# A change to a kernel

A Trainium2 kernel in raw Bass. Each change is traced through the code before it is run; then its result is given, and at the end why.

## The inputs

From the reference program:

~~~python
kernel_name = 'mk_perceiver_d1_seqx_r2_18a80c'
~~~

The reference program's inputs, by name, type and shape:

~~~text
x: float32 [4, 128, 512]
ctx_768: float32 [4, 2048, 384]
L0_xattn_Wq: float32 [512, 512]
L0_xattn_bq: float32 [512]
L0_xattn_Wk: float32 [384, 512]
L0_xattn_bk: float32 [512]
L0_xattn_Wv: float32 [384, 512]
L0_xattn_bv: float32 [512]
L0_attn_W_dq: float32 [512, 128]
L0_attn_W_uq: float32 [128, 512]
L0_attn_q_ln_g: float32 [128]
L0_attn_q_ln_b: float32 [128]
L0_attn_W_dkv: float32 [512, 128]
L0_attn_W_ukv: float32 [128, 1024]
L0_attn_kv_ln_g: float32 [128]
L0_attn_kv_ln_b: float32 [128]
L0_attn_W_o: float32 [512, 512]
L0_ffn_gate_w: float32 [16, 512]
L0_ffn_bias_e: float32 [16]
L0_ffn_up_w: float32 [16, 256, 512]
L0_ffn_down_w: float32 [16, 512, 256]
L0_ffn_shared_up: float32 [1024, 512]
L0_ffn_shared_down: float32 [512, 1024]
~~~

## The kernel

This version passes the check below. Parts that the changes do not touch are left out, as marked.

~~~python
from contextlib import ExitStack
import numpy as np
import concourse.bass as bass
from concourse import mybir
P = 128
F32 = mybir.dt.float32
F32R = mybir.dt.float32r
U8 = mybir.dt.uint8
ALU = mybir.AluOpType
ACT = mybir.ActivationFunctionType
AX = mybir.AxisListType
SHARED_BLOCKS = 4
def layer_program(nc, x, ctx_in, wq, wkT, wv, wd, wu, woT, experts, bq, bk, bv, gate, bias_e,
                  gammas_betas, out):
    NB, S, D = x.shape
    NKEY, TD = ctx_in.shape[1:]
    DC = D // P
    TC = TD // P
    CHUNK = 512
    KT = CHUNK // P
    NCH = NKEY // CHUNK
    G = NB * NCH
    HEADS = 16
    DH = D // HEADS
    ROWS = P // DH
    HT = HEADS // ROWS
    NX = experts.shape[0]
    NE = gate.shape[2]
    NSH = NX - NE
    IC = 2
    HALF = DC * IC * P
    T = NB * S
    GROUPS, PER, TOP_GROUPS, TOP_K, ROUTED_SCALE = 4, 4, 2, 4, 2.5
# ... lines 34 to 41 left out
    with ExitStack() as es:
        def sb(name, shape, dt=F32):
            return es.enter_context(nc.sbuf_tensor(name, shape, dt))
        def at(name, shape, offset, dt=F32):
            return nc.alloc_sbuf_tensor_at(name, shape, dt, offset=offset)
        def f32(ap):
            return ap.bitcast(F32)
        def sem(name):
            return es.enter_context(nc.semaphore(name))
        ident = sb("ident", [P, P])
# ... lines 52 to 54 left out
        earlier = sb("earlier", [P, NE, NE])
# ... lines 56 to 62 left out
        bias_s = sb("bias_s", [P, NE])
# ... lines 64 to 66 left out
        xT_h = sb("xT_h", [P, DC, T], F32R)
        xT_l = sb("xT_l", [P, DC, T], F32R)
        raw = sb("raw", [P, 2, 2 * HALF])
        uw_at = -(-nc.sbuf_base // 32) * 32
        sb("uw_space", [P, 4 * HALF])
        UW = at("UW", [P, 4 * HALF], uw_at, F32R)
        DW = sb("DW", [P, 4 * HALF], F32R)
# ... lines 74 to 92 left out
        hmax = sb("hmax", [P, NB, HEADS])
        hnb = sb("hnb", [P, NB, HEADS])
        hden = sb("hden", [P, NB, HEADS])
        hrd = sb("hrd", [P, NB, HEADS])
        wq_h, wq_l = UW[:, 0:2 * HALF], UW[:, 2 * HALF:4 * HALF]
# ... lines 98 to 108 stand in the diff
        d_w = [[DW[:, (2 * p + i) * HALF:(2 * p + i + 1) * HALF] for i in range(2)] for p in range(2)]
        start = -(-nc.sbuf_base // 32) * 32
        RING_B, CT_B, QK_B, S_B, WT_B = RING * KT * TD * 4, 4 * TC * CHUNK * 4, 2 * TC * T * 4, 2 * NKEY * 4, 2 * CHUNK * 4
        sb("arena", [P, (RING_B + CT_B + QK_B + S_B + WT_B) // 4])
        ring_at = start
        ct_at = ring_at + RING_B
        qk_at = ct_at + CT_B
        s_at = qk_at + QK_B
        wt_at = s_at + S_B
        ring = at("ring", [P, RING, KT, TD], ring_at)
        cT = at("cT", [P, 2, 2, TC, CHUNK], ct_at, F32R)
        qk_h = at("qk_h", [P, TC, T], qk_at, F32R)
        qk_l = at("qk_l", [P, TC, T], qk_at + TC * T * 4, F32R)
        sc = at("sc", [P, 2, NKEY], s_at)
        wT = at("wT", [P, 2, CHUNK], wt_at)
# ... lines 124 to 129 stand in the diff
        gl = at("gl", [P, 2, IC, T], ct_at + 8192, F32R)
        y = at("y", [P, NB, D], s_at)
        r_exp = at("r_exp", [P, NB, NE], qk_at)
        r_one = at("r_one", [P, NB, NE], qk_at + 256)
        r_sco = at("r_sco", [P, NB, NE], qk_at + 512)
        r_sc = at("r_sc", [P, NB, NE], qk_at + 768)
        r_pair = at("r_pair", [P, NB * GROUPS, 6], qk_at + 1024)
        r_gs = at("r_gs", [P, NB, GROUPS], qk_at + 1536)
        r_g1 = at("r_g1", [P, NB, GROUPS, GROUPS], qk_at + 1664)
        r_g2 = at("r_g2", [P, NB, GROUPS, GROUPS], qk_at + 1920)
        r_gr = at("r_gr", [P, NB, GROUPS], qk_at + 2176)
        r_gm = at("r_gm", [P, NB, GROUPS], qk_at + 2304)
        r_msk = at("r_msk", [P, NB, NE], qk_at + 2432)
        r_w = at("r_w", [P, NB, NE], qk_at + 2688)
        r_sum = at("r_sum", [P, NB], qk_at + 2944)
        cw = at("cw", [P, NB, NE], qk_at + 2976)
        cwT = at("cwT", [NE, T], qk_at + 3232)
        r_c1 = at("r_c1", [P, NB, NE, NE], s_at)
        r_c2 = at("r_c2", [P, NB, NE, NE], s_at + 4096)
        cw_dram = nc.dram_tensor("cw_dram", (NE, T), F32, kind="Internal").ap()
        bank = [es.enter_context(nc.psum_tensor(f"bank{i}", [P, 512], F32)) for i in range(8)]
        x_in, small_in = [sem(f"x_in{b}") for b in range(NB)], sem("small_in")
        raw_in = [sem("raw_in0"), sem("raw_in1")]
        ctx_at = [sem(f"ctx_in{i}") for i in range(RING)]
        consts = sem("consts")
        w_hi, w_lo, w_lo_pool = sem("w_hi"), sem("w_lo"), sem("w_lo_pool")
        LO_Q, LO_V, LO_D, LO_O = 1, 2, 3, 4
        u_hi, u_lo, d_hi, d_lo = sem("u_hi"), sem("u_lo"), sem("d_hi"), sem("d_lo")
        var_ok, rstd_ok, xn_ok, xT_mm, xhi_ok, xlo_ok = (sem(n) for n in ("var_ok", "rstd_ok", "xn_ok", "xT_mm", "xhi_ok", "xlo_ok"))
        small_ok, wu_in = sem("small_ok"), sem("wu_in")
        bv_ok = sem("bv_ok")
        q_mm, qhi_ok, qlo_ok, qk_mm, qkhi_ok, qklo_ok, c_mm, c_ok = (sem(n) for n in (
            "q_mm", "qhi_ok", "qlo_ok", "qk_mm", "qkhi_ok", "qklo_ok", "c_mm", "c_ok"))
        cT_mm, cThi_ok, cTlo_ok, s_mm, s_ok, xnb_ok, w_ok, wT_mm, wT_ok, o_mm, o_ok = (sem(n) for n in (
            "cT_mm", "cThi_ok", "cTlo_ok", "s_mm", "s_ok", "xnb_ok", "w_ok", "wT_mm", "wT_ok", "o_mm", "o_ok"))
        oT_mm, oThi_ok, oTlo_ok, att_mm, down_mm, var2_ok, rstd2_ok, cqn_ok, cqT_mm, cf_ok = (sem(n) for n in (
            "oT_mm", "oThi_ok", "oTlo_ok", "att_mm", "down_mm", "var2_ok", "rstd2_ok", "cqn_ok", "cqT_mm", "cf_ok"))
        qkv_mm, qkv_ok, hs_mm, hnb_ok, exp_ok, hrd_ok, hw_ok, hwT_mm, hwT_ok, a_mm, ahi_ok, alo_ok, wo_mm, x2_ok = (sem(n) for n in (
            "qkv_mm", "qkv_ok", "hs_mm", "hnb_ok", "exp_ok", "hrd_ok", "hw_ok", "hwT_mm", "hwT_ok", "a_mm", "ahi_ok", "alo_ok", "wo_mm", "x2_ok"))
        lg_mm, rexp_ok, cw_ok, cwT_mm, cwT_ok, cw_out = (sem(n) for n in ("lg_mm", "rexp_ok", "cw_ok", "cwT_mm", "cwT_ok", "cw_out"))
        cwb_in = [sem(f"cwb_in{i}") for i in range(4)]
        up_mm, relu_ok, sq_ok, g_ok, acc_mm, y_mm, y_ok, y_out = (sem(n) for n in (
            "up_mm", "relu_ok", "sq_ok", "g_ok", "acc_mm", "y_mm", "y_ok", "y_out"))
        dve_link, pool_link = sem("dve_link"), sem("pool_link")
# ... lines 174 to 176 left out
        def tok(b):
            return slice(b * S, (b + 1) * S)
        LAG = 5
        POST = NCH - 1 + LAG + 1
        U_STEP = POST + 4
        UNITS = NB * ROWS
        WO_STEP = U_STEP + ROWS - 1 + 3
# ... lines 184 to 189 stand in the diff
            return 0 if u % 2 and U_STEP + u > G else 6
        def batch_at(step, first):
            b, r = divmod(step - first, NCH)
            return b if r == 0 and 0 <= b < NB else None
        def unit_at(step, lag):
            u = step - U_STEP - lag
            return u if 0 <= u < UNITS else None
# ... lines 197 to 204 stand in the diff
            for b in range(NB):
                sp.dma_start(res[:, b, :], x[b]).then_inc(x_in[b], 16)
            sp.dma_start(raw[:, 0, :], wq[:, :, :].rearrange("p c n -> p (c n)")).then_inc(raw_in[0], 16)
            def load_chunk(g):
                b, c = divmod(g, NCH)
# ... lines 210 to 219 left out
            sp.dma_start(bias_s[:], bias_e.partition_broadcast(P)).then_inc(small_in, 16)
# ... lines 221 to 264 left out
        def _(pool):
# ... lines 266 to 286 left out
            nc.gpsimd.tensor_tensor(wk_l, raw[:, 1, 0:DC * TD], f32(wk_h), ALU.subtract).then_inc(w_lo_pool, 1)
            pool.wait_ge(xn_ok, NB)
            pool.wait_ge(small_in, 16 * NSMALL)
            nc.gpsimd.tensor_tensor(res[:], res[:], bv_s[:].unsqueeze(1).to_broadcast([P, NB, D]), ALU.add).then_inc(bv_ok, 1)
            for step in range(1, STEPS):
# ... lines 292 to 296 left out
                if (u := unit_at(step, 1)) is not None:
# ... lines 298 to 301 left out
                    nc.gpsimd.tensor_tensor(w3, w3, rd, ALU.mult).then_inc(hw_ok, 1)
# ... lines 303 to 305 left out
        def _(act_e):
            copy = nc.scalar.copy
            def item_hi(n, dst, cols):
                act_e.wait_ge(raw_in[n % 2], 16 * (n // 2 + 1))
                copy(dst, raw[:, n % 2, 0:cols]).then_inc(w_hi, 1)
            def up_hi(pair, p):
                act_e.wait_ge(raw_in[p], (pair + IN_SLOT[p] + 1) * 16)
                copy(u_w[p][0], raw[:, p, 0:HALF]).then_inc(u_hi, 1)
            def down_hi(e, p):
                copy(d_w[p][0], raw[:, p, HALF:2 * HALF]).then_inc(d_hi, 1)
            def rows_hi(n, b, src):
                act_e.wait_ge(xT_mm, n + 1)
                copy(xT_h[:, :, tok(b)], src[:, :].rearrange("p (c t) -> p c t", c=DC)).then_inc(xhi_ok, 1)
            def chunk_hi(g, t):
                act_e.wait_ge(cT_mm, TC * g + t + 1)
# ... lines 321 to 326 stand in the diff
            item_hi(W_K, wk_h, DC * TD)
            for t in range(TC):
                chunk_hi(0, t)
            act_e.wait_ge(small_in, 16 * NSMALL)
            for j in range(DC):
                act_e.wait_ge(q_mm, j + 1)
                nc.scalar.activation(qT_h[:, j, :], bank[4 + j][:], ACT.Identity, bias=bq_s[:, j:j + 1]).then_inc(qhi_ok, 1)
            for t in range(TC):
                act_e.wait_ge(qk_mm, t + 1)
                copy(qk_h[:, t, :], bank[4 + t][:]).then_inc(qkhi_ok, 1)
# ... lines 337 to 343 stand in the diff
                    if step < U_STEP:
                        chunk_hi(step, 2)
                g = step - LAG
                if 0 <= g < G:
                    act_e.wait_ge(wT_mm, g + 1)
                    if g >= 2:
                        act_e.wait_ge(o_mm, g - 1)
                    copy(wT[:, g % 2, :], bank[B_W][:]).then_inc(wT_ok, 1)
# ... lines 352 to 355 left out
                if step == 2:
                    item_hi(W_D, wd_h, HALF)
                if step == G + 1:
                    act_e.wait_ge(s_mm, G)
                    item_hi(W_O, wo_w[:, 0, :], DC * D)
                if (u := unit_at(step, 2)) is not None:
# ... lines 362 to 373 stand in the diff
                        copy(qk_s[:, i, :], bank[(B_S, B_POST)[i]][:]).then_inc(qkv_ok, 1)
                if (u := unit_at(step, 0)) is not None:
                    b, r = divmod(u, ROWS)
                    act_e.wait_ge(hnb_ok, u + 1)
                    if u >= 2:
                        act_e.wait_ge(hwT_mm, u - 1)
# ... lines 380 to 387 left out
                if (b := batch_at(step, POST + 2)) is not None:
                    act_e.wait_ge(cqT_mm, b + 1)
                    act_e.wait_ge(qkv_mm, 3 * b)
# ... lines 391 to 394 left out
                if (b := batch_at(step, POST + 3)) is not None:
                    act_e.wait_ge(qkv_mm, 3 * b + 3)
                    copy(v_s[:, b % 2, :], bank[B_S][:]).then_inc(qkv_ok, 1)
                if (b := batch_at(step, NCH)) is not None:
                    act_e.wait_ge(xnb_ok, b + 1)
                    for c in range(NCH):
# ... lines 401 to 423 stand in the diff
                    down_hi(e + 1, (e + 1) % 2)
            with act_e.Fori(0, PAIRS) as i:
                for p in range(2):
                    e = i * 2 + NSH + p
                    squares(e, p)
                    up_hi(i + NSH // 2 + 1, p)
                    act_e.wait_ge(acc_mm, e)
                    down_hi(e + 1, 1 - p)
            squares(NX - 2, 0)
            act_e.wait_ge(acc_mm, NX - 2)
# ... lines 434 to 436 left out
        def _(dve):
            V_ = nc.vector
            links = [0]
            def link(ins):
                links[0] += 1
                ins.then_inc(dve_link, 1)
                dve.wait_ge(dve_link, links[0])
            def item_lo(n, hi, lo, cols):
                dve.wait_ge(w_hi, n + 1)
                V_.tensor_tensor(lo, raw[:, n % 2, 0:cols], f32(hi), ALU.subtract).then_inc(w_lo, 1)
            def up_lo(e, p):
                dve.wait_ge(u_hi, e + 1)
                V_.tensor_tensor(u_w[p][1], raw[:, p, 0:HALF], f32(u_w[p][0]), ALU.subtract).then_inc(u_lo, 1)
            def down_lo(e, p):
                dve.wait_ge(d_hi, e + 1)
                V_.tensor_tensor(d_w[p][1], raw[:, p, HALF:2 * HALF], f32(d_w[p][0]), ALU.subtract).then_inc(d_lo, 1)
            def moments(n, b):
                link(V_.bn_stats(stats[:, n, :], res[:, b, :]))
                link(V_.bn_aggr(mv[:, n, :], stats[:, n, :]))
                V_.tensor_scalar(var[:, n:n + 1], mv[:, n, 1:2], EPS, None, ALU.add).then_inc(var_ok, 1)
            def normalise(n, b):
# ... lines 458 to 460 left out
                V_.tensor_scalar(xn[:, n % 2, :], res[:, b, :], mv[:, n, 0:1], rstd[:, n:n + 1],
                                 ALU.subtract, ALU.mult).then_inc(xn_ok, 1)
            def rows_lo(n, b, src):
                dve.wait_ge(xhi_ok, n + 1)
                V_.tensor_tensor(xT_l[:, :, tok(b)], src[:, :].rearrange("p (c t) -> p c t", c=DC),
                                 f32(xT_h[:, :, tok(b)]), ALU.subtract).then_inc(xlo_ok, 1)
            def mask_and_max(u):
# ... lines 468 to 470 left out
                link(V_.scalar_tensor_tensor(out=masked[:].rearrange("p (j k) -> p j k", j=HT), in0=s3, scalar=0.0,
                                             in1=upper[:].unsqueeze(1).to_broadcast([P, HT, P]), op0=ALU.is_equal, op1=ALU.max))
                link(V_.copy_predicated(bank[hs_bank(u)][:], masked[:], lowest[:, 0:1].to_broadcast([P, HT * P])))
                link(V_.tensor_reduce(out=hmax[:, b, r * HT:(r + 1) * HT], in_=s3, op=ALU.max, axis=AX.X))
                V_.tensor_scalar(hnb[:, b, r * HT:(r + 1) * HT], hmax[:, b, r * HT:(r + 1) * HT], -HSCALE, None,
                                 ALU.mult).then_inc(hnb_ok, 1)
            def inverse_sums(u):
# ... lines 478 to 483 stand in the diff
            for b in range(NB):
                normalise(b, b)
            dve.wait_ge(w_hi, W_Q + 1)
            V_.tensor_tensor(wq_l[:, HALF:2 * HALF], raw[:, 0, HALF:2 * HALF], f32(wq_h[:, HALF:2 * HALF]),
                             ALU.subtract).then_inc(w_lo, 1)
            for b in range(NB):
                rows_lo(b, b, bank[4 + b])
            def chunk_lo(g, t):
                dve.wait_ge(cThi_ok, TC * g + t + 1)
                V_.tensor_tensor(cT[:, g % 2, 1, t, :], bank[t_bank(g, t)][:], f32(cT[:, g % 2, 0, t, :]),
                                 ALU.subtract).then_inc(cTlo_ok, 1)
            dve.wait_ge(small_in, 16 * NSMALL)
            link(V_.tensor_copy(bk2[:, :, 0], bk_s[:]))
            V_.tensor_tensor(bk2[:, :, 1], bk_s[:], f32(bk2[:, :, 0]), ALU.subtract).then_inc(small_ok, 1)
            link(V_.tensor_copy(gate_h[:], gate_s[:]))
            V_.tensor_tensor(gate_l[:], gate_s[:], f32(gate_h[:]), ALU.subtract).then_inc(small_ok, 1)
            for t in range(TC):
                chunk_lo(0, t)
            for j in range(DC):
                dve.wait_ge(qhi_ok, j + 1)
                V_.scalar_tensor_tensor(out=qT_l[:, j, :], in0=bank[4 + j][:], scalar=bq_s[:, j:j + 1],
                                        in1=f32(qT_h[:, j, :]), op0=ALU.add, op1=ALU.subtract).then_inc(qlo_ok, 1)
            for t in range(TC):
                dve.wait_ge(qkhi_ok, t + 1)
                V_.tensor_tensor(qk_l[:, t, :], bank[4 + t][:], f32(qk_h[:, t, :]), ALU.subtract).then_inc(qklo_ok, 1)
            dve.wait_ge(c_mm, 1)
            V_.tensor_reduce(out=ccol[:], in_=bank[3][:, 0:2 * NB].rearrange("p (b i) -> p b i", b=NB),
                             op=ALU.add, axis=AX.X).then_inc(c_ok, 1)
            dve.wait_ge(c_ok, 1)
# ... lines 513 to 519 stand in the diff
                    if step < U_STEP:
                        chunk_lo(step, 2)
                if (b := batch_at(step, POST + 1)) is not None:
                    dve.wait_ge(att_mm, b + 1)
                    dve.wait_ge(bv_ok, 1)
                    link(V_.tensor_tensor(res[:, b, :], bank[B_POST][:], res[:, b, :], ALU.add))
# ... lines 526 to 535 left out
                if 0 <= g < G:
                    b, c = divmod(g, NCH)
                    dve.wait_ge(s_mm, g + 1)
                    if b >= 2:
                        dve.wait_ge(wT_mm, NCH * (b - 2) + c + 1)
                    V_.tensor_scalar(sc[:, b % 2, c * CHUNK:(c + 1) * CHUNK], bank[B_S][:], ccol[:, b:b + 1], None,
                                     ALU.add, ALU.max, accum_out=xmax[:, g:g + 1]).then_inc(s_ok, 1)
                    if c == NCH - 1:
                        dve.wait_ge(s_ok, g + 1)
                        link(V_.reduce_max(xm[:, b:b + 1], xmax[:, NCH * b:NCH * (b + 1)], AX.X))
                        V_.tensor_scalar(xnb[:, b:b + 1], xm[:, b:b + 1], -XSCALE, None, ALU.mult).then_inc(xnb_ok, 1)
                if U_STEP <= step < G:
                    chunk_lo(step, 2)
                if step == 1:
                    item_lo(W_V, wv_w[:, 0, :], wv_w[:, 1, :], TC * D)
                if step == 2:
                    item_lo(W_D, wd_h, wd_l, HALF)
                if step == G + 1:
                    item_lo(W_O, wo_w[:, 0, :], wo_w[:, 1, :], DC * D)
                if (b := batch_at(step, POST)) is not None:
# ... lines 556 to 562 stand in the diff
                        last = V_.bn_stats(stats2[:, b, i, :], bank[B_POST][:, i * P:(i + 1) * P])
                    link(last)
                    for i in range(2):
                        last = V_.bn_aggr(mv2[:, b, i, :], stats2[:, b, i, :])
                    link(last)
                    V_.tensor_scalar(var2[:, b, :], mv2[:, b, :, 1], EPS, None, ALU.add).then_inc(var2_ok, 1)
# ... lines 569 to 575 left out
                if (b := batch_at(step, POST - 1)) is not None:
                    dve.wait_ge(o_mm, NCH * (b + 1))
                    link(V_.reduce_sum(xsum[:, b:b + 1], xden[:, NCH * b:NCH * (b + 1)], AX.X))
                    link(V_.reciprocal(xrd[:, b:b + 1], xsum[:, b:b + 1]))
                    if b >= 1:
                        dve.wait_ge(oT_mm, b)
                    V_.tensor_scalar(onorm[:], bank[B_O][:, 0:TD], xrd[:, b:b + 1], None, ALU.mult).then_inc(o_ok, 1)
                if (b := batch_at(step, WO_STEP)) is not None:
                    dve.wait_ge(wo_mm, b + 1)
# ... lines 585 to 651 stand in the diff
                for p in range(2):
                    e = i * 2 + NSH + p
                    dve.wait_ge(acc_mm, e - 1)
                    gated(e, p, True)
                    up_lo(e + 2, p)
                    down_lo(e + 1, 1 - p)
            dve.wait_ge(acc_mm, NX - 3)
            gated(NX - 2, 0, True)
            down_lo(NX - 1, 1)
            dve.wait_ge(acc_mm, NX - 2)
            gated(NX - 1, 1, True)
            for b in range(NB):
                dve.wait_ge(y_mm, b + 1)
                V_.tensor_tensor(y[:, b, :], bank[B_ACC[b]][:], res[:, b, :], ALU.add).then_inc(y_ok, 1)
        @block.tensor
        def _(pe):
            mm = nc.tensor.matmul
            def split_mm(dst, a, b, start, stop):
                mm(dst, a[0], b[1], start=start, stop=False)
                mm(dst, a[0], b[0], start=False, stop=False)
                return mm(dst, a[1], b[0], start=False, stop=stop)
            def rows_T(n, dst):
                pe.wait_ge(xn_ok, n + 1)
                for c in range(DC):
                    last = nc.tensor.transpose(dst[:, c * P:(c + 1) * P], xn[:, n % 2, c * P:(c + 1) * P], ident[:])
                last.then_inc(xT_mm, 1)
# ... lines 678 to 696 left out
            pe.wait_ge(xlo_ok, NB)
# ... lines 698 to 710 left out
                    if c == DC - 1:
                        last.then_inc(qk_mm, 1)
            pe.wait_ge(small_ok, 2)
            for b in range(NB):
                for c in range(DC):
# ... lines 716 to 721 stand in the diff
                b, r = divmod(u, ROWS)
                rows = slice(r * DH, (r + 1) * DH)
                pe.wait_ge(qkv_ok, 3 * b + 2)
                before = [v for v in range(u) if hs_bank(v) == hs_bank(u)]
                if before:
                    pe.wait_ge(exp_ok, before[-1] + 1)
                elif u > 0:
                    pe.wait_ge(cTlo_ok, TC * G)
# ... lines 730 to 733 left out
            for step in range(1, STEPS):
# ... lines 735 to 743 left out
                if 0 <= g < G:
                    b, c = divmod(g, NCH)
                    pe.wait_ge(w_ok, g + 1)
                    if (u := unit_at(step, 3)) is not None:
                        pe.wait_ge(hwT_ok, u + 1)
# ... lines 749 to 771 left out
                if (u := unit_at(step, 2)) is not None:
                    pe.wait_ge(hw_ok, u + 1)
                    if step - LAG < G:
                        pe.wait_ge(wT_ok, step - LAG + 1)
                    elif u >= 1:
                        pe.wait_ge(hwT_ok, u)
# ... lines 778 to 780 left out
                if (b := batch_at(step, POST)) is not None:
                    pe.wait_ge(o_ok, b + 1)
                    if b >= 1:
                        pe.wait_ge(qkv_ok, 3 * b - 1)
# ... lines 785 to 787 left out
                if (b := batch_at(step, POST + 2)) is not None:
                    pe.wait_ge(w_lo, LO_D)
                    pe.wait_ge(xlo_ok, norm_no["middle", b] + 1)
# ... lines 791 to 795 left out
                if (b := batch_at(step, POST + 3)) is not None:
# ... lines 797 to 800 left out
                    else:
                        pe.wait_ge(x2_ok, b - 1)
                    for i in range(2):
                        for j in range(HT):
                            last = mm(bank[(B_S, B_POST)[i]][:, j * P:(j + 1) * P], wu_s[:, i * D + j * P:i * D + (j + 1) * P],
# ... lines 806 to 823 stand in the diff
                    unit_scores(u)
                g = step - LAG
                if 0 <= g < G:
                    b, c = divmod(g, NCH)
                    pe.wait_ge(wT_ok, g + 1)
                    if c == 0 and b >= 1:
                        pe.wait_ge(o_ok, b)
# ... lines 831 to 834 left out
                if (u := unit_at(step, 2)) is not None:
                    b, r = divmod(u, ROWS)
                    rows = slice(r * DH, (r + 1) * DH)
                    pe.wait_ge(hwT_ok, u + 1)
                    pe.wait_ge(qkv_ok, 3 * b + 3)
                    if r == 0 and b >= 1:
                        pe.wait_ge(alo_ok, b)
# ... lines 842 to 848 stand in the diff
                    pe.wait_ge(oTlo_ok, b + 1)
                    for t in range(TC):
                        last = split_mm(bank[B_POST][:], (oT_h[:, t * P:(t + 1) * P], oT_l[:, t * P:(t + 1) * P]),
                                        (wv_w[:, 0, t * D:(t + 1) * D], wv_w[:, 1, t * D:(t + 1) * D]), t == 0, t == TC - 1)
                    last.then_inc(att_mm, 1)
                if (b := batch_at(step, POST + 1)) is not None:
                    rows_T(norm_no["middle", b], bank[B_POST])
                if (b := batch_at(step, POST + 2)) is not None:
                    pe.wait_ge(cqn_ok, b + 1)
                    for i in range(2):
                        last = nc.tensor.transpose(bank[B_POST][:, i * P:(i + 1) * P], cqn[:, i * P:(i + 1) * P], ident[:])
                    last.then_inc(cqT_mm, 1)
# ... lines 861 to 911 stand in the diff
                for p in range(2):
                    e = i * 2 + NSH + p
                    up(e + 1, 1 - p)
                    down(e, p)
            up(NX - 1, 1)
            down(NX - 2, 0)
            down(NX - 1, 1, final=True)
def kernel(**inputs):
# ... lines 920 to 922 left out
    D = a["x"].shape[2]
# ... lines 924 to 959 left out
~~~

## The check

Each version is built for the chip and then run in the instruction-level simulator with its race detector on. The run must end, and the outputs must be finite and agree with the reference within bounds. A version can fail by a data race, a semaphore race, a deadlock, NaN or inf, wrong values, a read of memory that it has not written, or a refusal by the build. The simulator fills memory that was never written with NaN and refuses most reads of bytes that still belong to an earlier tile.

## Change 1, to the kernel above

~~~diff
--- before.py
+++ after.py
@@ -98,11 +98,11 @@
         wk_h, wk_l = DW[:, 0:DC * TD], DW[:, DC * TD:2 * DC * TD]
         wu_s = at("wu_s", [P, 3 * D], uw_at)
         cf = at("cf", [P, 2, P], uw_at + 4 * 3 * D)
-        hwT = at("hwT", [P, 2, HT * P], uw_at + 4 * 2 * HALF)
+        hwT_first = at("hwT_first", [P, 2, HT * P], uw_at + 4 * 2 * HALF)
         onorm = at("onorm", [P, TD], uw_at + 4 * 3 * HALF)
         cqn = at("cqn", [P, 2 * P], uw_at + 4 * (3 * HALF + TD))
         oT_h, oT_l = DW[:, 2 * HALF:2 * HALF + TD], DW[:, 2 * HALF + TD:2 * HALF + 2 * TD]
-        aT = DW[:, 2 * HALF + 2 * TD:3 * HALF + 2 * TD].rearrange("p (i t) -> p i t", i=2)
+        aT_first = DW[:, 2 * HALF + 2 * TD:3 * HALF + 2 * TD].rearrange("p (i t) -> p i t", i=2)
         masked = sb("masked", [P, HT * P], U8)
         wd_h, wd_l = DW[:, 0:HALF], DW[:, HALF:2 * HALF]
         u_w = [[UW[:, (2 * p + i) * HALF:(2 * p + i + 1) * HALF] for i in range(2)] for p in range(2)]
@@ -124,6 +124,12 @@
         qT_h = at("qT_h", [P, DC, T], s_at, F32R)
         qT_l = at("qT_l", [P, DC, T], s_at + DC * T * 4, F32R)
         wo_w = at("wo_w", [P, 2, DC * D], ct_at, F32R)
+        hwT_last = at("hwT_last", [P, 2, HT * P], ring_at)
+        aT_last = at("aT_last", [P, 2, HT * P], ring_at + 4096, F32R)
+        def hwT(u):
+            return (hwT_first if u < NB * ROWS // 2 else hwT_last)[:, u % 2, :]
+        def aT(b, i):
+            return (aT_first if b < NB // 2 else aT_last)[:, i, :]
         cwb = at("cwb", [P, NE, T], ring_at)
         act = at("act", [P, 2, IC, T], ring_at + 32768)
         gh = at("gh", [P, 2, IC, T], ct_at, F32R)
@@ -184,6 +190,17 @@
         STEPS = WO_STEP + NCH * (NB - 1) + 3
         B_S, B_W, B_O, B_POST, B_A = 2, 3, 4, 5, 7
         B_ACC, B_UP = (B_O, 1, 2, 3), ((6, 7), (5, 0))
+        B_ACC, B_UP = (1, B_O, B_A, B_S), ((B_POST, 0), (6, B_W))
+        def rows_bank(b):
+            return 1 if b < NB // 2 else B_S
+        FIRST = 2
+        HT_TOK = T // 2
+        SPLIT_STEP = 25
+        UP_STEP, DOWN_STEP = (26, 28), ((30, 30), (31, 32))
+        def half_bank(e, h):
+            return B_UP[e][0] if h else B_POST
+        def half(h):
+            return slice(h * HT_TOK, (h + 1) * HT_TOK)
         def t_bank(g, t):
             return (0, 1, 2 if g == 0 else 6 if g < U_STEP else 0)[t]
         def hs_bank(u):
@@ -197,8 +214,6 @@
         order = sorted([(POST + 1 + NCH * b, "middle", b) for b in range(NB)] +
                        [(WO_STEP + 1 + NCH * b, "last", b) for b in range(NB)])
         norm_no = {(kind, b): NB + i for i, (_, kind, b) in enumerate(order)}
-        def logits_of(step):
-            return [b for b in range(NB) if step == max(WO_STEP + 2 + NCH * b, G + LAG + 1)]
         block = es.enter_context(nc.Block())
         @block.sync
         def _(sp):
@@ -321,6 +336,19 @@
                 if g >= 2 and t == 0:
                     act_e.wait_ge(s_mm, g - 1)
                 copy(cT[:, g % 2, 0, t, :], bank[t_bank(g, t)][:]).then_inc(cThi_ok, 1)
+            def squares(e, p):
+                for m in range(IC):
+                    act_e.wait_ge(up_mm, IC * e + m + 1)
+                    nc.scalar.activation(act[:, p, m, :], bank[B_UP[p][m]][:], ACT.Relu).then_inc(relu_ok, 1)
+                    act_e.wait_ge(relu_ok, IC * e + m + 1)
+                    nc.scalar.activation(act[:, p, m, :], act[:, p, m, :], ACT.Square).then_inc(sq_ok, 1)
+            def squares_half(e, h):
+                k = FIRST * h + e + 1
+                a = act[:, e, :, half(h)]
+                act_e.wait_ge(up_mm, k)
+                nc.scalar.activation(a, bank[half_bank(e, h)][:].rearrange("p (m t) -> p m t", m=IC), ACT.Relu).then_inc(relu_ok, 1)
+                act_e.wait_ge(relu_ok, k)
+                nc.scalar.activation(a, a, ACT.Square).then_inc(sq_ok, 1)
             item_hi(W_Q, wq_h, 2 * HALF)
             for b in range(NB):
                 rows_hi(b, b, bank[4 + b])
@@ -337,7 +365,7 @@
             for step in range(1, STEPS):
                 if (b := batch_at(step, WO_STEP)) is not None:
                     act_e.wait_ge(a_mm, ROWS * (b + 1))
-                    copy(aT[:, 0, :], bank[B_A][:]).then_inc(ahi_ok, 1)
+                    copy(aT(b, 0), bank[B_A][:]).then_inc(ahi_ok, 1)
                 if step < G:
                     chunk_hi(step, 0)
                     chunk_hi(step, 1)
@@ -362,12 +390,12 @@
                     act_e.wait_ge(hwT_mm, u + 1)
                     if u >= 2:
                         act_e.wait_ge(a_mm, u - 1)
-                    copy(hwT[:, u % 2, :], bank[B_W][:]).then_inc(hwT_ok, 1)
+                    copy(hwT(u), bank[B_W][:]).then_inc(hwT_ok, 1)
                 if (b := batch_at(step, POST)) is not None:
                     act_e.wait_ge(oT_mm, b + 1)
                     copy(oT_h, bank[B_POST][:, 0:TD]).then_inc(oThi_ok, 1)
                 if (b := batch_at(step, WO_STEP + 1)) is not None:
-                    rows_hi(norm_no["last", b], b, bank[1])
+                    rows_hi(norm_no["last", b], b, bank[rows_bank(b)])
                 if (b := batch_at(step, POST + 3)) is not None:
                     for i in range(2):
                         act_e.wait_ge(qkv_mm, 3 * b + i + 1)
@@ -401,23 +429,21 @@
                         w = sc[:, b % 2, c * CHUNK:(c + 1) * CHUNK]
                         nc.scalar.activation(w, w, ACT.Exp, bias=xnb[:, b:b + 1], scale=XSCALE,
                                              accum_out=xden[:, NCH * b + c:NCH * b + c + 1]).then_inc(w_ok, 1)
-                if step == STEPS - 6:
-                    up_hi(0, 0)
-                if step == STEPS - 4:
-                    down_hi(0, 0)
-                if step == STEPS - 2:
-                    up_hi(0, 1)
-                    down_hi(1, 1)
-            act_e.wait_ge(lg_mm, 1)
-            nc.scalar.activation(r_exp[:].rearrange("p b e -> p (b e)"), bank[B_O][:, 0:NB * NE], ACT.Exp, scale=-1.0).then_inc(rexp_ok, 1)
-            def squares(e, p):
-                for m in range(IC):
-                    act_e.wait_ge(up_mm, IC * e + m + 1)
-                    nc.scalar.activation(act[:, p, m, :], bank[B_UP[p][m]][:], ACT.Relu).then_inc(relu_ok, 1)
-                    act_e.wait_ge(relu_ok, IC * e + m + 1)
-                    nc.scalar.activation(act[:, p, m, :], act[:, p, m, :], ACT.Square).then_inc(sq_ok, 1)
+                if (b := batch_at(step, WO_STEP + 2)) is not None:
+                    act_e.wait_ge(lg_mm, b + 1)
+                    nc.scalar.activation(r_exp[:, b, :], bank[rows_bank(b)][:, 0:NE], ACT.Exp, scale=-1.0).then_inc(rexp_ok, 1)
+                for e in range(FIRST):
+                    if step == UP_STEP[e]:
+                        squares_half(e, 0)
+                    if step == SPLIT_STEP + 2 * e:
+                        up_hi(0, e)
+                    if step == SPLIT_STEP + 2 * e + 1:
+                        down_hi(e, e)
             for e in range(NSH):
-                squares(e, e % 2)
+                if e < FIRST:
+                    squares_half(e, 1)
+                else:
+                    squares(e, e % 2)
                 up_hi(e // 2 + 1, e % 2)
                 if e >= 1:
                     act_e.wait_ge(acc_mm, e)
@@ -478,6 +504,57 @@
                 b, r = divmod(u, ROWS)
                 dve.wait_ge(exp_ok, u + 1)
                 V_.reciprocal(hrd[:, b, r * HT:(r + 1) * HT], hden[:, b, r * HT:(r + 1) * HT]).then_inc(hrd_ok, 1)
+            weighted, ghi_ok = sem("weighted"), sem("ghi_ok")
+            def gated(e, p, routed):
+                for m in range(IC):
+                    k = IC * e + m + 1
+                    dve.wait_ge(sq_ok, k)
+                    a = act[:, p, m, :]
+                    if routed:
+                        V_.tensor_tensor(a, a, cwb[:, bass.ds(e - NSH, 1), :].rearrange("p e t -> p (e t)"), ALU.mult).then_inc(weighted, 1)
+                        dve.wait_ge(weighted, k - IC * NSH)
+                    V_.tensor_copy(gh[:, p, m, :], a).then_inc(ghi_ok, 1)
+                    dve.wait_ge(ghi_ok, k)
+                    V_.tensor_tensor(gl[:, p, m, :], a, f32(gh[:, p, m, :]), ALU.subtract).then_inc(g_ok, 1)
+            def gated_half(e, h):
+                k = FIRST * h + e + 1
+                a = act[:, e, :, half(h)]
+                dve.wait_ge(sq_ok, k)
+                V_.tensor_copy(gh[:, e, :, half(h)], a).then_inc(ghi_ok, 1)
+                dve.wait_ge(ghi_ok, k)
+                V_.tensor_tensor(gl[:, e, :, half(h)], a, f32(gh[:, e, :, half(h)]), ALU.subtract).then_inc(g_ok, 1)
+            def flat(t):
+                return t[:].rearrange("p b e -> p (b e)")
+            def ranks(dst, c1, c2, v, n):
+                mine = v[:].unsqueeze(3).to_broadcast([P, NB, n, n])
+                other = v[:].unsqueeze(2).to_broadcast([P, NB, n, n])
+                V_.tensor_tensor(c1[:], other, mine, ALU.is_gt)
+                link(V_.tensor_tensor(c2[:], other, mine, ALU.is_equal))
+                link(V_.tensor_tensor(c2[:], c2[:], earlier[:, 0:n, 0:n].unsqueeze(1).to_broadcast([P, NB, n, n]), ALU.mult))
+                link(V_.tensor_tensor(c1[:], c1[:], c2[:], ALU.add))
+                link(V_.tensor_reduce(out=dst[:], in_=c1[:], op=ALU.add, axis=AX.X))
+            def routing():
+                dve.wait_ge(rexp_ok, NB)
+                link(V_.tensor_scalar(flat(r_one), flat(r_exp), 1.0, None, ALU.add))
+                link(V_.reciprocal(flat(r_sco), flat(r_one)))
+                link(V_.tensor_tensor(r_sc[:], r_sco[:], bias_s[:].unsqueeze(1).to_broadcast([P, NB, NE]), ALU.add))
+                v = r_sc[:].rearrange("p b (g e) -> p (b g) e", g=GROUPS)
+                V_.tensor_tensor(r_pair[:, :, 0:3], v[:, :, 0:3], v[:, :, 1:4], ALU.add)
+                V_.tensor_tensor(r_pair[:, :, 3:5], v[:, :, 0:2], v[:, :, 2:4], ALU.add)
+                link(V_.tensor_tensor(r_pair[:, :, 5:6], v[:, :, 0:1], v[:, :, 3:4], ALU.add))
+                link(V_.tensor_reduce(out=flat(r_gs), in_=r_pair[:], op=ALU.max, axis=AX.X))
+                ranks(r_gr, r_g1, r_g2, r_gs, GROUPS)
+                link(V_.tensor_scalar(flat(r_gm), flat(r_gr), float(TOP_GROUPS), None, ALU.is_lt))
+                link(V_.tensor_tensor(r_msk[:].rearrange("p b (g e) -> p (b g) e", g=GROUPS), v,
+                                      flat(r_gm).unsqueeze(2).to_broadcast([P, NB * GROUPS, PER]), ALU.mult))
+                ranks(r_w, r_c1, r_c2, r_msk, NE)
+                link(V_.scalar_tensor_tensor(out=flat(r_w), in0=flat(r_w), scalar=float(TOP_K), in1=flat(r_sco),
+                                             op0=ALU.is_lt, op1=ALU.mult))
+                link(V_.tensor_reduce(out=r_sum[:], in_=r_w[:], op=ALU.add, axis=AX.X))
+                link(V_.tensor_scalar(r_sum[:], r_sum[:], 1e-20, None, ALU.add))
+                link(V_.reciprocal(r_sum[:], r_sum[:]))
+                V_.scalar_tensor_tensor(out=cw[:], in0=r_w[:], scalar=ROUTED_SCALE, in1=r_sum[:].unsqueeze(2).to_broadcast([P, NB, NE]),
+                                        op0=ALU.mult, op1=ALU.mult).then_inc(cw_ok, 1)
             for b in range(NB):
                 dve.wait_ge(x_in[b], 16)
                 moments(b, b)
@@ -513,7 +590,7 @@
             for step in range(1, STEPS):
                 if (b := batch_at(step, WO_STEP)) is not None:
                     dve.wait_ge(ahi_ok, b + 1)
-                    V_.tensor_tensor(aT[:, 1, :], bank[B_A][:], f32(aT[:, 0, :]), ALU.subtract).then_inc(alo_ok, 1)
+                    V_.tensor_tensor(aT(b, 1), bank[B_A][:], f32(aT(b, 0)), ALU.subtract).then_inc(alo_ok, 1)
                 if step < G:
                     chunk_lo(step, 0)
                     chunk_lo(step, 1)
@@ -556,7 +633,7 @@
                     dve.wait_ge(oThi_ok, b + 1)
                     V_.tensor_tensor(oT_l, bank[B_POST][:, 0:TD], f32(oT_h), ALU.subtract).then_inc(oTlo_ok, 1)
                 if (b := batch_at(step, WO_STEP + 1)) is not None:
-                    rows_lo(norm_no["last", b], b, bank[1])
+                    rows_lo(norm_no["last", b], b, bank[rows_bank(b)])
                 if (b := batch_at(step, POST + 2)) is not None:
                     dve.wait_ge(down_mm, b + 1)
                     for i in range(2):
@@ -585,67 +662,26 @@
                     V_.tensor_tensor(res[:, b, :], bank[B_S][:], res[:, b, :], ALU.add).then_inc(x2_ok, 1)
                     dve.wait_ge(x2_ok, b + 1)
                     moments(norm_no["last", b], b)
-                if step == STEPS - 6:
-                    up_lo(0, 0)
-                if step == STEPS - 4:
-                    down_lo(0, 0)
-                if step == STEPS - 2:
-                    up_lo(1, 1)
-                    down_lo(1, 1)
-            def flat(t):
-                return t[:].rearrange("p b e -> p (b e)")
-            def ranks(dst, c1, c2, v, n):
-                mine = v[:].unsqueeze(3).to_broadcast([P, NB, n, n])
-                other = v[:].unsqueeze(2).to_broadcast([P, NB, n, n])
-                V_.tensor_tensor(c1[:], other, mine, ALU.is_gt)
-                link(V_.tensor_tensor(c2[:], other, mine, ALU.is_equal))
-                link(V_.tensor_tensor(c2[:], c2[:], earlier[:, 0:n, 0:n].unsqueeze(1).to_broadcast([P, NB, n, n]), ALU.mult))
-                link(V_.tensor_tensor(c1[:], c1[:], c2[:], ALU.add))
-                link(V_.tensor_reduce(out=dst[:], in_=c1[:], op=ALU.add, axis=AX.X))
-            dve.wait_ge(rexp_ok, 1)
-            link(V_.tensor_scalar(flat(r_one), flat(r_exp), 1.0, None, ALU.add))
-            link(V_.reciprocal(flat(r_sco), flat(r_one)))
-            link(V_.tensor_tensor(r_sc[:], r_sco[:], bias_s[:].unsqueeze(1).to_broadcast([P, NB, NE]), ALU.add))
-            v = r_sc[:].rearrange("p b (g e) -> p (b g) e", g=GROUPS)
-            V_.tensor_tensor(r_pair[:, :, 0:3], v[:, :, 0:3], v[:, :, 1:4], ALU.add)
-            V_.tensor_tensor(r_pair[:, :, 3:5], v[:, :, 0:2], v[:, :, 2:4], ALU.add)
-            link(V_.tensor_tensor(r_pair[:, :, 5:6], v[:, :, 0:1], v[:, :, 3:4], ALU.add))
-            link(V_.tensor_reduce(out=flat(r_gs), in_=r_pair[:], op=ALU.max, axis=AX.X))
-            ranks(r_gr, r_g1, r_g2, r_gs, GROUPS)
-            link(V_.tensor_scalar(flat(r_gm), flat(r_gr), float(TOP_GROUPS), None, ALU.is_lt))
-            link(V_.tensor_tensor(r_msk[:].rearrange("p b (g e) -> p (b g) e", g=GROUPS), v,
-                                  flat(r_gm).unsqueeze(2).to_broadcast([P, NB * GROUPS, PER]), ALU.mult))
-            ranks(r_w, r_c1, r_c2, r_msk, NE)
-            link(V_.scalar_tensor_tensor(out=flat(r_w), in0=flat(r_w), scalar=float(TOP_K), in1=flat(r_sco),
-                                         op0=ALU.is_lt, op1=ALU.mult))
-            link(V_.tensor_reduce(out=r_sum[:], in_=r_w[:], op=ALU.add, axis=AX.X))
-            link(V_.tensor_scalar(r_sum[:], r_sum[:], 1e-20, None, ALU.add))
-            link(V_.reciprocal(r_sum[:], r_sum[:]))
-            V_.scalar_tensor_tensor(out=cw[:], in0=r_w[:], scalar=ROUTED_SCALE, in1=r_sum[:].unsqueeze(2).to_broadcast([P, NB, NE]),
-                                    op0=ALU.mult, op1=ALU.mult).then_inc(cw_ok, 1)
-            weighted = sem("weighted")
-            def gated(e, p, routed):
-                for m in range(IC):
-                    k = IC * e + m + 1
-                    dve.wait_ge(sq_ok, k)
-                    a = act[:, p, m, :]
-                    if routed:
-                        V_.tensor_tensor(a, a, cwb[:, bass.ds(e - NSH, 1), :].rearrange("p e t -> p (e t)"), ALU.mult).then_inc(weighted, 1)
-                        dve.wait_ge(weighted, k - IC * NSH)
-                    V_.tensor_copy(gh[:, p, m, :], a).then_inc(ghi_ok, 1)
-                    dve.wait_ge(ghi_ok, k)
-                    V_.tensor_tensor(gl[:, p, m, :], a, f32(gh[:, p, m, :]), ALU.subtract).then_inc(g_ok, 1)
-            ghi_ok = sem("ghi_ok")
-            for e in range(NSH):
-                if e >= 2:
-                    dve.wait_ge(acc_mm, e - 1)
+                for e in range(FIRST):
+                    if step == UP_STEP[e] + 1:
+                        gated_half(e, 0)
+                    if step == SPLIT_STEP + 2 * e:
+                        up_lo(e, e)
+                    if step == SPLIT_STEP + 2 * e + 1:
+                        down_lo(e, e)
+            for e in range(FIRST):
+                gated_half(e, 1)
+                up_lo(e + 2, e)
+            routing()
+            down_lo(FIRST, 0)
+            for e in range(FIRST, NSH):
+                dve.wait_ge(acc_mm, e - 1)
                 gated(e, e % 2, False)
-                if e == 2:
+                if e == FIRST:
                     dve.wait_ge(cwT_mm, 1)
-                    V_.tensor_copy(cwT[:, :], bank[B_UP[1][0]][0:NE, :]).then_inc(cwT_ok, 1)
+                    V_.tensor_copy(cwT[:, :], bank[B_UP[0][0]][0:NE, :]).then_inc(cwT_ok, 1)
                 up_lo(e + 2, e % 2)
-                if e >= 1:
-                    down_lo(e + 1, (e + 1) % 2)
+                down_lo(e + 1, (e + 1) % 2)
             for i in range(4):
                 dve.wait_ge(cwb_in[i], 16)
             with dve.Fori(0, PAIRS) as i:
@@ -716,6 +752,40 @@
                     mm(bank[3][:, 2 * b:2 * b + 2], qT_h[:, c, tok(b)], bk2[:, c, :], start=c == 0, stop=False)
                     last = mm(bank[3][:, 2 * b:2 * b + 2], qT_l[:, c, tok(b)], bk2[:, c, :], start=False, stop=c == DC - 1)
             last.then_inc(c_mm, 1)
+            def up(e, p, read=True):
+                pe.wait_ge(u_lo, e + 1)
+                for m in range(IC):
+                    if read:
+                        pe.wait_ge(relu_ok, IC * (e - 2) + m + 1)
+                    for c in range(DC):
+                        o = c * IC * P + m * P
+                        last = split_mm(bank[B_UP[p][m]][:], (u_w[p][0][:, o:o + P], u_w[p][1][:, o:o + P]),
+                                        (xT_h[:, c, :], xT_l[:, c, :]), c == 0, c == DC - 1)
+                    last.then_inc(up_mm, 1)
+            def down_tile(e, p, b, first=False, final=False):
+                for m in range(IC):
+                    o = m * D
+                    last = split_mm(bank[B_ACC[b]][:], (gh[:, p, m, tok(b)], gl[:, p, m, tok(b)]),
+                                    (d_w[p][0][:, o:o + D], d_w[p][1][:, o:o + D]), first and m == 0, final and m == IC - 1)
+                return last
+            def down(e, p, final=False):
+                pe.wait_ge(d_lo, e + 1)
+                pe.wait_ge(g_ok, IC * (e + 1))
+                for b in range(NB):
+                    last = down_tile(e, p, b, final=final)
+                    if final:
+                        last.then_inc(y_mm, 1)
+                if not final:
+                    last.then_inc(acc_mm, 1)
+            def up_half(e, h):
+                pe.wait_ge(u_lo, e + 1)
+                for m in range(IC):
+                    for c in range(DC):
+                        o = c * IC * P + m * P
+                        last = split_mm(bank[half_bank(e, h)][:, m * HT_TOK:(m + 1) * HT_TOK],
+                                        (u_w[e][0][:, o:o + P], u_w[e][1][:, o:o + P]),
+                                        (xT_h[:, c, half(h)], xT_l[:, c, half(h)]), c == 0, c == DC - 1)
+                last.then_inc(up_mm, 1)
             def early(u):
                 return u % ROWS != 0 and u >= ROWS + 2
             def unit_scores(u):
@@ -806,18 +876,20 @@
                                       cf[:, i, :], start=True, stop=True)
                         last.then_inc(qkv_mm, 1)
                 if (b := batch_at(step, WO_STEP + 1)) is not None:
-                    if b >= 1:
-                        pe.wait_ge(xlo_ok, norm_no["last", b - 1] + 1)
-                    rows_T(norm_no["last", b], bank[1])
+                    if b == 1:
+                        pe.wait_ge(rexp_ok, b)
+                    elif b >= 2:
+                        pe.wait_ge(x2_ok, b + 1)
+                    rows_T(norm_no["last", b], bank[rows_bank(b)])
                 if (b := batch_at(step, WO_STEP)) is not None:
                     pe.wait_ge(w_lo, LO_O)
                     pe.wait_ge(alo_ok, b + 1)
                     if b < NB - 1:
                         pe.wait_ge(qkv_ok, 3 * (b + 2))
                     else:
-                        pe.wait_ge(x2_ok, b)
+                        pe.wait_ge(rexp_ok, b)
                     for j in range(HT):
-                        last = split_mm(bank[B_S][:], (aT[:, 0, j * P:(j + 1) * P], aT[:, 1, j * P:(j + 1) * P]),
+                        last = split_mm(bank[B_S][:], (aT(b, 0)[:, j * P:(j + 1) * P], aT(b, 1)[:, j * P:(j + 1) * P]),
                                         (wo_w[:, 0, j * D:(j + 1) * D], wo_w[:, 1, j * D:(j + 1) * D]), j == 0, j == HT - 1)
                     last.then_inc(wo_mm, 1)
                 if (u := unit_at(step, -1)) is not None and early(u):
@@ -842,7 +914,7 @@
                     for j in range(HT):
                         h = j * ROWS + r
                         last = mm(bank[B_A][rows, j * P:(j + 1) * P], v_s[:, b % 2, h * DH:(h + 1) * DH],
-                                  hwT[:, u % 2, j * P:(j + 1) * P], start=True, stop=True)
+                                  hwT(u)[:, j * P:(j + 1) * P], start=True, stop=True)
                     last.then_inc(a_mm, 1)
                 if (b := batch_at(step, POST)) is not None:
                     pe.wait_ge(w_lo, LO_V)
@@ -861,51 +933,49 @@
                 if (b := batch_at(step, POST + 3)) is not None:
                     pe.wait_ge(qkv_ok, 3 * b + 1)
                     mm(bank[B_S][:], cf[:, 1, :], wu_s[:, 2 * D:3 * D], start=True, stop=True).then_inc(qkv_mm, 1)
-                for b in logits_of(step):
+                if (b := batch_at(step, WO_STEP + 2)) is not None:
                     pe.wait_ge(xlo_ok, norm_no["last", b] + 1)
-                    pe.wait_ge(o_ok, NB)
                     for c in range(DC):
-                        last = split_mm(bank[B_O][:, b * NE:(b + 1) * NE], (xT_h[:, c, tok(b)], xT_l[:, c, tok(b)]),
+                        last = split_mm(bank[rows_bank(b)][:, 0:NE], (xT_h[:, c, tok(b)], xT_l[:, c, tok(b)]),
                                         (gate_h[:, c, :], gate_l[:, c, :]), c == 0, c == DC - 1)
-                    if b == NB - 1:
-                        last.then_inc(lg_mm, 1)
-            def up(e, p, first=False):
-                pe.wait_ge(u_lo, e + 1)
-                for m in range(IC):
-                    if not first:
-                        pe.wait_ge(relu_ok, IC * (e - 2) + m + 1)
-                    for c in range(DC):
-                        o = c * IC * P + m * P
-                        last = split_mm(bank[B_UP[p][m]][:], (u_w[p][0][:, o:o + P], u_w[p][1][:, o:o + P]),
-                                        (xT_h[:, c, :], xT_l[:, c, :]), c == 0, c == DC - 1)
-                    last.then_inc(up_mm, 1)
-            def down(e, p, first=False, final=False):
-                pe.wait_ge(d_lo, e + 1)
-                for b in range(NB):
-                    for m in range(IC):
-                        if b == 0:
-                            pe.wait_ge(g_ok, IC * e + m + 1)
-                        o = m * D
-                        last = split_mm(bank[B_ACC[b]][:], (gh[:, p, m, tok(b)], gl[:, p, m, tok(b)]),
-                                        (d_w[p][0][:, o:o + D], d_w[p][1][:, o:o + D]), first and m == 0, final and m == IC - 1)
-                    if final:
-                        last.then_inc(y_mm, 1)
-                if not final:
-                    last.then_inc(acc_mm, 1)
-            up(0, 0, first=True)
-            up(1, 1, first=True)
-            pe.wait_ge(rexp_ok, 1)
-            down(0, 0, first=True)
-            up(2, 0)
-            down(1, 1)
+                    last.then_inc(lg_mm, 1)
+                for e in range(FIRST):
+                    if step == UP_STEP[e]:
+                        pe.wait_ge(xlo_ok, norm_no["last", 1] + 1)
+                        if e == 0:
+                            pe.wait_ge(qkv_ok, 3 * NB - 1)
+                        else:
+                            pe.wait_ge(relu_ok, e)
+                        up_half(e, 0)
+                    for b in range(2):
+                        if step == DOWN_STEP[e][b]:
+                            pe.wait_ge(d_lo, e + 1)
+                            pe.wait_ge(g_ok, e + 1)
+                            if e == 0:
+                                pe.wait_ge(rexp_ok, 2)
+                            down_tile(e, e, b, first=e == 0)
+            for e in range(FIRST):
+                pe.wait_ge(relu_ok, FIRST)
+                up_half(e, 1)
+            pe.wait_ge(rexp_ok, NB)
+            def down_half(e):
+                pe.wait_ge(g_ok, FIRST + e + 1)
+                for b in (2, 3):
+                    last = down_tile(e, e, b, first=e == 0)
+                last.then_inc(acc_mm, 1)
+            down_half(0)
+            pe.wait_ge(relu_ok, FIRST + 1)
+            up(2, 0, read=False)
+            down_half(1)
+            pe.wait_ge(relu_ok, FIRST + 2)
+            up(3, 1, read=False)
             pe.wait_ge(cw_ok, 1)
-            pe.wait_ge(relu_ok, IC + 1)
+            pe.wait_ge(relu_ok, IC * 2 + 1)
             for b in range(NB):
-                last = nc.tensor.transpose(bank[B_UP[1][0]][0:NE, tok(b)], cw[:, b, :], ident[:])
+                last = nc.tensor.transpose(bank[B_UP[0][0]][0:NE, tok(b)], cw[:, b, :], ident[:])
             last.then_inc(cwT_mm, 1)
+            down(2, 0)
             pe.wait_ge(cwT_ok, 1)
-            up(3, 1)
-            down(2, 0)
             up(4, 0)
             down(3, 1)
             with pe.Fori(0, PAIRS) as i:
~~~

### Trace

1. Hunks in order.
- hwT and aT split into first parts (UW, DW) and last parts at ring_at and ring_at + 4096, behind accessors hwT(u) and aT(b, i).
- B_ACC becomes (1, 4, 7, 2) and B_UP ((5, 0), (6, 3)). New names are rows_bank, FIRST, HT_TOK, SPLIT_STEP, UP_STEP, DOWN_STEP, half_bank and half; logits_of goes.
- ACT: squares moves up and squares_half is new. rows_hi reads rows_bank(b), the Exp runs per batch, and the expert splits move to steps 25 to 28.
- DVE: gated moves up, routing becomes a function and gated_half is new. Half 0 runs inside the step loop, on act, gh, gl, sq_ok, ghi_ok and g_ok.
- PE: up and down move up, with up_half, down_tile and down_half new. The logits go to rows_bank(b), two half passes and four down tiles enter the loop, and the tail is reordered.

2. Sizes. Banks hold 512 columns and `bank[B_ACC[b]][:]` is added to `res[:, b, :]`, so D = 512 and DC = 4. t_bank has three entries, so TC = 3 and TD = 384. HEADS = 16 gives DH = 32, ROWS = 4, HT = 4. There are four accumulator banks and four row tiles, so NB = 4, S = 128, T = 512, HALF = 1024. qT_h and qT_l at s_at need 16384 bytes; in S_B = 2 * NKEY * 4 that means NKEY of 2048, NCH = 4. The literal steps agree: POST = 9, U_STEP = 13, WO_STEP = 19, STEPS = 19 + 12 + 3 = 34. G = 16.

3. Schedule. WO_STEP falls at 19, 23, 27, 31; row transposes at 20, 24, 28, 32; logits at 21, 25, 29, 33. Up halves run at 26 and 28, gated halves at 27 and 29, down tiles at 30 (expert 0: both at 30) and 31, 32 (expert 1).

4. hwT_last and aT_last over the ring. Unit 8 is copied at step 23. The last context chunk, g = 15, is consumed by PE at step 20, before the transposes that raise hwT_mm to 9, and the Trainium skill's TensorE page says matmuls complete in program order. `act_e.wait_ge(hwT_mm, u + 1)` closes it. The two tiles are 4096 bytes each and do not overlap. cwb comes over them only after cwT, long after step 31.

5. Do the early weight splits cover live bytes? up_hi at step 25 writes UW words 0 to 1023 and up_lo 1024 to 2047. wu_s (0 to 1535) and cf (1536 to 1791) are last read at step 24, and ACT has waited for qkv_mm 12 there. At step 27 words 2048 to 4095 go; hwT_first ended with unit 7, onorm and cqn with batch 3 at steps 20 to 23. d_w[1] at step 28 covers aT_first, whose last reader is wo for b = 1 at step 23. The raw DMA waits are left out, so nothing rests on them.

6. PSUM. Half 0 of expert 0 goes to bank 5 at step 26 behind `pe.wait_ge(qkv_ok, 3 * NB - 1)`, that is 11, the B_POST copy of batch 3. Expert 1 reuses bank 5 behind relu_ok 1. Within the bank m = 0 is complete before m = 1 starts, so clearing bits loses no sum. Bank 1 becomes the batch 0 accumulator at step 30 after rexp_ok 2. Bank 2 takes wo b = 3 after rexp_ok 3, rows b = 3 after x2_ok 4, and the accumulator after rexp_ok 4. None of these conflicts.

7. Does the loop hang? PE 26 raises up_mm 1, ACT 26 raises sq_ok 1, DVE 27 consumes it; PE 28 needs relu_ok 1; PE 31 needs rexp_ok 3, from ACT 29. No cycle appears.

8. gh and gl now get written inside the loop. What lives there? `gh = at("gh", [P, 2, IC, T], ct_at, F32R)` is 2 * 2 * 512 * 4 = 8192 bytes from ct_at. `gl` is the next 8192 bytes. And `wo_w = at("wo_w", [P, 2, DC * D], ct_at, F32R)` is 2 * 2048 * 4 = 16384 bytes from ct_at. gh therefore lies exactly on wo_w[:, 0, :], and gl on wo_w[:, 1, :]. Formerly gated ran after the loop, when wo was spent.

9. Trace wo for each batch. wo_w is filled at step 17. b = 0 and 1 read it at steps 19 and 23, intact. At step 27, PE reads it for b = 2. DVE at step 27 first runs `dve.wait_ge(wo_mm, b + 1)`, value 3, with the residual add; `gated_half(0, 0)` follows at the end of that step. So b = 2 is ordered before the overwrite.

10. gated_half(0, 0) writes gh[:, 0, :, 0:256], words 0 to 255 and 512 to 767 of ct_at: wo_w[:, 0, 0:256] and wo_w[:, 0, 512:768], the high weights of j = 0 and j = 1, output columns 0 to 255. gl does the same to the low weights. At step 29 gated_half(1, 0) writes words 1024 to 1279 and 1536 to 1791, the same columns for j = 2 and j = 3.

11. At step 31 PE runs wo for b = 3, reading `wo_w[:, 0, j * D:(j + 1) * D]` and its low part for j = 0 to 3. No line reloads wo_w. Columns 0 to 255 are now multiplied by squared activations of experts 0 and 1 instead of the projection weights.

12. Is that read a race or ordered? PE first takes `pe.wait_ge(alo_ok, b + 1)`, value 4, which DVE raises at step 31, behind its writes of steps 27 and 29. The PSUM page of the Trainium skill states that the VectorE queue is strict FIFO. gh writes are also waited for through ghi_ok. By step 31 PE has also waited for g_ok 1 at step 30. The overwrite is ordered before the read, hence finite wrong weights rather than an unordered access.

13. Consequence: x2 of batch 3 is wrong in half its columns through `V_.tensor_tensor(res[:, b, :], bank[B_S][:], res[:, b, :], ALU.add)`. This feeds its norm, its routing, every expert and the final residual. The bytes are written and finite, so NaN is not expected.

14. Weighing: the overlap is certain on every schedule, since DVE reaches step 29 before it raises alo_ok 4. The other new accesses traced close. Batches 0 to 2 escape; batch 3 is forecast to come out far from the reference, and wrong values is the expected first failure. A race report is the lesser possibility, should the detector not credit DVE queue order for the gl writes.

Verdict before the run: it gives wrong values (chance of passing: 4 in 100).

### Result

The version read memory that it had not written, or went out of bounds.

~~~text
RuntimeError: Attempt to read data for sbuf tensor wo_w_63 (id: 66) accessed memory that's potentially conflicting with
  - gl_69 (line 46, 
~~~

## Trying a fix

Steps 8 to 12 found the overlap: the message's wo_w is read over bytes that gl now holds, and the text is cut at "(line 46,". gh has the same slip, so both need 8192 bytes clear of wo_w, r_c1, r_c2 and y.

~~~diff
--- before.py
+++ after.py
@@ -133,6 +133,6 @@
         cwb = at("cwb", [P, NE, T], ring_at)
         act = at("act", [P, 2, IC, T], ring_at + 32768)
-        gh = at("gh", [P, 2, IC, T], ct_at, F32R)
-        gl = at("gl", [P, 2, IC, T], ct_at + 8192, F32R)
+        gh = at("gh", [P, 2, IC, T], ct_at + 16384, F32R)
+        gl = at("gl", [P, 2, IC, T], s_at + 8192, F32R)
         y = at("y", [P, NB, D], s_at)
         r_exp = at("r_exp", [P, NB, NE], qk_at)
~~~

gh takes bytes 16384 to 24575 of CT_B, past wo_w and dead once s_mm reaches 16. gl takes the upper half of S_B, where sc is last read at step 20 and where y, r_c1 and r_c2 end at 8192. The first gated half comes at step 27, so both places should be free. The risks left are a hidden reader of the arena and a second fault later in the reordered tail. Chance of passing: 77 in 100.

The patched version passed the check.

The run confirms that no printed or left-out access conflicts with `gh` and `gl` in their new places; both moved together, so neither move is proven alone, and the patched version was not run on a chip. The patch cures the overlap, adds no wait and gives up nothing of the change. The forecast's step 20 for `sc` rests on left-out transposes, though the printed `wT` copy of step 20 bounds it by waiting for `wT_mm` 16.

## Why change 1 failed

The deciding rule is in the check's statement: the simulator refuses most reads of bytes that still belong to an earlier tile. Tensors placed by offset count as different ones even where the order of the accesses is sound. Before the change `gated` ran after the step loop, when the last output projection had been read, so sharing the place was safe.

A chip would be harmed (not run): by the code, output columns 0 to 255 of batch 3 would be projected with expert activations in place of weights.

The trace in hindsight. Steps 8 to 11 reached the cause with the right bytes and steps. The ordering in step 12 holds, but its "hence finite wrong weights" and steps 13 and 14 went wrong on the kind of failure. Step 13 says "The bytes are written and finite, so NaN is not expected", and step 14 forecasts wrong values. Both assumed that the simulator lets an ordered read through an older tensor's name return the newer tensor's data. The read at step 31 had to stop instead, before any output was compared. Finite wrong values is what the code implies for a chip, not the first failure here.

The lesser possibility of a race in step 14 is not supported: PE has taken `g_ok` 1 at step 30 and `alo_ok` 4 at step 31. The patched version has no such overlap.

To carry over. When work is moved earlier, list the tensors placed by offset over its output bytes and find their last read in the new order. If an older tensor is still read under its own name after the newer one has written those bytes, and nothing has rewritten the older tensor in between, this check stops at most such reads before comparing values.
